# A change to a kernel

A Trainium2 kernel in Tile. Each change is traced through the code before it is run; then its result is given, and at the end why.

## The inputs

From the reference program:

~~~python
kernel_name = 'mk_decoder_preln_d4_seqx_r8_5da453'
~~~

The reference program's inputs, by name, type and shape:

~~~text
x: float32 [32, 128, 128]
ctx_1024: float32 [32, 128, 128]
mask_BxS2_ik0: int32 [32, 128]
mask_BxSxS2_fk0: float32 [32, 128, 128]
L0_attn_in_proj_w: float32 [800, 128]
L0_attn_conv_w: float32 [512, 4]
L0_attn_conv_b: float32 [512]
L0_attn_dt_bias: float32 [32]
L0_attn_A_log: float32 [32]
L0_attn_D_skip: float32 [32]
L0_attn_norm_w: float32 [256]
L0_attn_out_proj_w: float32 [128, 256]
L0_attn_ln_w: float32 [128]
L0_attn_ln_b: float32 [128]
L0_xattn_Wq1: float32 [128, 512]
L0_xattn_Wk1: float32 [128, 512]
L0_xattn_Wv1: float32 [128, 512]
L0_xattn_Wk2: float32 [128, 512]
L0_xattn_Wv2: float32 [128, 512]
L0_xattn_Wo: float32 [512, 128]
L0_xattn_bo: float32 [128]
L0_ffn_gate_w: float32 [16, 128]
L0_ffn_gate_bias: float32 [16]
L0_ffn_Wg: float32 [16, 64, 128]
L0_ffn_Wu: float32 [16, 64, 128]
L0_ffn_Wd: float32 [16, 128, 64]
L0_ffn_Ws_g: float32 [128, 128]
L0_ffn_Ws_u: float32 [128, 128]
L0_ffn_Ws_d: float32 [128, 128]
L1_attn_Wc_down: float32 [128, 64]
L1_attn_Wq_up: float32 [64, 128]
L1_attn_Wkv_up: float32 [64, 16]
L1_attn_Wc_proj: float32 [128, 128]
L1_xattn_Wq: float32 [128, 128]
L1_xattn_bq: float32 [128]
L1_xattn_Wk: float32 [128, 128]
L1_xattn_bk: float32 [128]
L1_xattn_Wv: float32 [128, 128]
L1_xattn_bv: float32 [128]
L1_xattn_Wo: float32 [128, 128]
L1_xattn_bo: float32 [128]
L1_ffn_rw1: float32 [128, 128]
L1_ffn_rb1: float32 [128]
L1_ffn_rw2: float32 [128, 8]
L1_ffn_rb2: float32 [8]
L1_ffn_ew1: float32 [8, 128, 256]
L1_ffn_eb1: float32 [8, 256]
L1_ffn_ew2: float32 [8, 256, 128]
L1_ffn_eb2: float32 [8, 128]
L2_attn_wq: float32 [128, 128]
L2_attn_bq: float32 [128]
L2_attn_wk: float32 [128, 128]
L2_attn_bk: float32 [128]
L2_attn_wv: float32 [128, 128]
L2_attn_bv: float32 [128]
L2_xattn_wq: float32 [128, 128]
L2_xattn_wk: float32 [128, 128]
L2_xattn_wv: float32 [128, 128]
L2_xattn_fc_w: float32 [128, 128]
L2_xattn_fc_b: float32 [128]
L2_xattn_rel_table: float32 [511, 16]
L2_ffn_Wr: float32 [128, 8]
L2_ffn_Wu: float32 [7, 128, 512]
L2_ffn_Wg: float32 [7, 128, 512]
L2_ffn_Wd: float32 [7, 512, 128]
L2_ffn_Wu_s: float32 [128, 512]
L2_ffn_Wg_s: float32 [128, 512]
L2_ffn_Wd_s: float32 [512, 128]
L3_attn_key_param: float32 [1, 32, 128]
L3_attn_Wq: float32 [128, 128]
L3_attn_bq: float32 [128]
L3_attn_Wk: float32 [128, 128]
L3_attn_bk: float32 [128]
L3_attn_Wv: float32 [128, 128]
L3_attn_bv: float32 [128]
L3_attn_Wo: float32 [128, 128]
L3_attn_bo: float32 [128]
L3_xattn_Wout: float32 [128, 128]
L3_xattn_bout: float32 [128]
L3_ffn_weight_q: int8 [128, 128]
L3_ffn_weight_scale: float32 [128]
L3_ffn_bias: float32 [128]
~~~

## The kernel

This version passes the check below.

~~~python
from contextlib import ExitStack
import numpy as np
import concourse.bacc as bacc
import concourse.bass as bass
import concourse.tile as tile
from concourse import mybir
from concourse.bass_utils import run_bass_kernel_spmd
F32 = mybir.dt.float32
BF16 = mybir.dt.bfloat16
I32 = mybir.dt.int32
I8 = mybir.dt.int8
AF = mybir.ActivationFunctionType
ALU = mybir.AluOpType
AX = mybir.AxisListType
PSUM = bass.MemoryType.PSUM
B, S, D = 32, 128, 128
G = 8
J = 4
UNIT = 1536
EPS = 1e-5
NEG = -(2.0**99)
class Columns:
    def __init__(self):
        self.at, self.parts, self.n = {}, [], 0
    def add(self, name, a):
        a = np.asarray(a)
        assert a.ndim == 2 and a.shape[0] <= 128, (name, a.shape)
        self.at[name] = (a.shape[0], self.n, a.shape[1])
        self.parts.append(a)
        self.n += a.shape[1]
    def array(self, rows=128):
        out = np.zeros((rows, self.n), np.float32)
        for a, (r, c, n) in zip(self.parts, self.at.values()):
            out[:r, c : c + n] = a
        return out
    def view(self, t, name, rows=None):
        r, c, n = self.at[name]
        return t[0 : rows or r, c : c + n]
def constants():
    p = np.arange(128)
    c = Columns()
    c.add("ident", np.eye(128))
    c.add("flip", np.eye(128)[::-1])
    c.add("upper", (p[:, None] <= p[None, :]) * 1.0)
    c.add("lower", (p[None, :] < p[:, None]) * 1.0)
    c.add("causal", np.where(p[None, :] > p[:, None], NEG, 0.0))
    c.add("hm4", ((p[:, None] % 32) // 8 == np.arange(4)[None, :]) * 1.0)
    c.add("hm16", (p[:, None] // 8 == np.arange(16)[None, :]) * 1.0)
    c.add("m4", (p[:, None] // 32 == np.arange(4)[None, :]) * 1.0)
    c.add("invk", np.broadcast_to(1.0 / np.arange(1, 33), (128, 32)))
    for e in (4, 8, 16):
        i = np.arange(e)
        c.add(f"tri{e}", np.broadcast_to(((i[None, :] < i[:, None]) * 1.0).reshape(1, -1), (128, e * e)))
    c.add("ones", np.ones((128, 128)))
    c.add("nhalf", np.full((128, 4), -0.5))
    return c
def split(w):
    n = w.shape[0] // 128
    return w.reshape(n, 128, -1).transpose(1, 0, 2).reshape(128, -1)
def layout(i):
    first, small, rows, wide = Columns(), Columns(), Columns(), Columns()
    w = i["L0_attn_in_proj_w"].T
    first.add("zd", np.concatenate([w[:, :256], w[:, 768:]], 1))
    first.add("xbc", w[:, 256:768])
    first.add("out", split(i["L0_attn_out_proj_w"].T))
    first.add("cw", split(i["L0_attn_conv_w"]))
    first.add("cb", split(i["L0_attn_conv_b"][:, None]))
    for name in ("A_log", "D_skip", "norm_w", "ln_w", "ln_b"):
        wide.add("m_" + name, i["L0_attn_" + name][None])
    wide.add("gate_bias", i["L0_ffn_gate_bias"][None])
    wide.add("qscale", i["L3_ffn_weight_scale"][None])
    wide.add("qbias", i["L3_ffn_bias"][None])
    rows.add("zd", np.concatenate([np.zeros(256, np.float32), i["L0_attn_dt_bias"]])[None])
    for name in ("L0_xattn_bo", "L1_xattn_bv", "L1_xattn_bo", "L1_ffn_rb2", "L2_attn_bv", "L2_xattn_fc_b",
                 "L3_attn_bv", "L3_attn_bo", "L3_xattn_bout"):
        rows.add(name, i[name][None])
    small.add("a1_down", i["L1_attn_Wc_down"])
    small.add("a1_q", i["L1_attn_Wq_up"])
    small.add("a1_k", np.tile(i["L1_attn_Wkv_up"][:, :8], (1, 16)))
    small.add("a1_v", i["L1_attn_Wkv_up"][:, 8:])
    small.add("a1_o", i["L1_attn_Wc_proj"])
    for name in ("Wq", "Wk", "Wv", "Wo"):
        small.add("x1_" + name, i["L1_xattn_" + name].T)
        small.add("a3_" + name, i["L3_attn_" + name])
    for name in ("wq", "wk", "wv"):
        small.add("a2_" + name, i["L2_attn_" + name].T)
        small.add("x2_" + name, i["L2_xattn_" + name].T)
    small.add("x2_fc", i["L2_xattn_fc_w"].T)
    small.add("f2_Wr", i["L2_ffn_Wr"])
    small.add("a3_kp", i["L3_attn_key_param"][0].T)
    small.add("x3_W", i["L3_xattn_Wout"].T)
    for name in ("L1_xattn_bq", "L1_xattn_bk", "L2_attn_bq", "L2_attn_bk", "L3_attn_bq", "L3_attn_bk", "L1_ffn_rb1"):
        small.add(name, i[name][:, None])
    small.add("f1_eb1", split(i["L1_ffn_eb1"].reshape(-1)[:, None]))
    small.add("f1_eb2", i["L1_ffn_eb2"])
    small.add("f1_rw1", i["L1_ffn_rw1"])
    small.add("f1_rw2", i["L1_ffn_rw2"])
    small.add("f0_gate", i["L0_ffn_gate_w"].T)
    small.add("f0_sg", i["L0_ffn_Ws_g"].T)
    small.add("f0_su", i["L0_ffn_Ws_u"].T)
    small.add("f0_sd", i["L0_ffn_Ws_d"].T)
    units = []
    def unit(*parts):
        n = sum(a.shape[1] for a in parts)
        units.append(np.concatenate([*parts, np.zeros((128, UNIT - n), np.float32)], 1))
    unit(i["L0_xattn_Wq1"], i["L0_xattn_Wk1"], i["L0_xattn_Wk2"])
    unit(i["L0_xattn_Wv1"], i["L0_xattn_Wv2"], split(i["L0_xattn_Wo"]))
    unit(i["L0_ffn_Wg"].transpose(2, 0, 1).reshape(128, 1024))
    unit(i["L0_ffn_Wu"].transpose(2, 0, 1).reshape(128, 1024))
    unit(split(i["L0_ffn_Wd"].transpose(0, 2, 1).reshape(1024, 128)))
    up = i["L1_ffn_ew1"].transpose(1, 0, 2).reshape(128, 2048)
    down = split(i["L1_ffn_ew2"].reshape(2048, 128))
    unit(up[:, :1024])
    unit(up[:, 1024:], down[:, :512])
    unit(down[:, 512:])
    for e in range(7):
        unit(i["L2_ffn_Wu"][e], i["L2_ffn_Wg"][e], split(i["L2_ffn_Wd"][e]))
    unit(i["L2_ffn_Wu_s"], i["L2_ffn_Wg_s"], split(i["L2_ffn_Wd_s"]))
    return first, small, wide, rows, np.concatenate(units, 1)
def program(ctx, tc, cols, x, ctxt, mask, drop, dfirst, dsmall, dwide, drows, dunits, dconst, drel, dwq, out):
    nc = tc.nc
    V, A, P, T, SY = nc.vector, nc.scalar, nc.gpsimd, nc.tensor, nc.sync
    cfirst, csmall, cwide, crows, cconst = cols
    const = ctx.enter_context(tc.tile_pool(name="const", bufs=1))
    units = ctx.enter_context(tc.tile_pool(name="units", bufs=6))
    big = ctx.enter_context(tc.tile_pool(name="big", bufs=1))
    mid = ctx.enter_context(tc.tile_pool(name="mid", bufs=1))
    sm = ctx.enter_context(tc.tile_pool(name="sm", bufs=4))
    pp = ctx.enter_context(tc.tile_pool(name="pp", bufs=6, space=PSUM))
    def ps(shape=(128, 512), dtype=F32):
        return pp.tile(list(shape), dtype, tag="ps", name="ps", bufs=6)
    def acc(shape=(128, 512)):
        return pp.tile(list(shape), F32, tag="acc", name="acc", bufs=2)
    def gbig(shape=(128, 2048)):
        return big.tile(list(shape), F32, tag="gbig", name="gbig", bufs=3)
    def bbig(shape=(128, 2048)):
        return big.tile(list(shape), F32, tag="bbig", name="bbig", bufs=4)
    def gmid(shape=(128, 512), dtype=F32):
        return mid.tile(list(shape), dtype, tag="gmid", name="gmid", bufs=7)
    def bmid(shape=(128, 512)):
        return mid.tile(list(shape), F32, tag="bmid", name="bmid", bufs=5)
    def small(*shape):
        return sm.tile([128, *shape], F32, tag=f"s{int(np.prod(shape))}", name="s")
    def mm(o, lhsT, rhs, start=True, stop=True):
        T.matmul(o, lhsT=lhsT, rhs=rhs, start=start, stop=stop)
    def flat(t):
        return t.rearrange("p a b -> p (a b)")
    def bc(ap, axis, n):
        ap = ap.unsqueeze(axis)
        shape = list(ap.shape)
        shape[axis] = n
        return ap.to_broadcast(shape)
    turn = [0]
    def evac(o, p):
        turn[0] ^= 1
        if turn[0]:
            A.copy(o, p)
        else:
            V.tensor_copy(o, p)
    cs = const.tile([128, cconst.n], F32, name="cs")
    SY.dma_start(out=cs, in_=dconst)
    K = {n: cconst.view(cs, n) for n in cconst.at}
    ident = K["ident"]
    xg = []
    for i in range(G):
        t = const.tile([128, J, D], F32, name=f"x{i}")
        SY.dma_start(out=t, in_=x[i * J : i * J + J].rearrange("b s d -> s b d"))
        xg.append(t)
        if i == 0:
            w0 = units.tile([128, cfirst.n], F32, tag="unit", name="w0")
            A.dma_start(out=w0, in_=dfirst)
            ww = const.tile([128, cwide.n], F32, name="ww")
            A.dma_start(out=ww, in_=dwide.to_broadcast([128, cwide.n]))
            wr = const.tile([1, crows.n], F32, name="wr")
            A.dma_start(out=wr, in_=drows)
    ws = const.tile([128, csmall.n], F32, name="ws")
    A.dma_start(out=ws, in_=dsmall)
    W0 = {n: cfirst.view(w0, n) for n in cfirst.at}
    WW = {n: cwide.view(ww, n, 128) for n in cwide.at}
    WR = {n: crows.view(wr, n) for n in crows.at}
    W = {n: csmall.view(ws, n) for n in csmall.at}
    U = {}
    def load_units(*which):
        for u in which:
            t = units.tile([128, UNIT], F32, tag="unit", name=f"u{u}") if u < 14 else gbig((128, UNIT))
            SY.dma_start(out=t, in_=dunits[:, u * UNIT : (u + 1) * UNIT])
            U[u] = t
    ones1 = K["ones"][0:1, :]
    identb = const.tile([128, 128], BF16, name="identb")
    V.tensor_copy(identb, ident)
    ctxT = [const.tile([128, 512], F32, name=f"ctxT{i}") for i in range(G)]
    def load_ctx(i):
        t = gmid((128, J, D))
        SY.dma_start(out=t, in_=ctxt[i * J : i * J + J].rearrange("b s d -> s b d"))
        return t
    def transposed(t, o, e=None):
        p = ps()
        for j in range(J):
            T.transpose(p[:, j * 128 : (j + 1) * 128], t[:, j, :], ident)
        (e or evac)(o, p)
        return o
    def norm(src, o):
        st, mv, rs = small(J, 6), small(J, 2), small(J)
        for j in range(J):
            V.bn_stats(st[:, j, :], src[:, j, :])
        for j in range(J):
            V.bn_aggr(mv[:, j, :], st[:, j, :])
        P.tensor_scalar(rs, mv[:, :, 1], EPS, None, ALU.add)
        P.tensor_tensor(rs, rs, K["nhalf"], ALU.pow)
        for j in range(J):
            V.tensor_scalar(o[:, j, :], src[:, j, :], mv[:, j, 0:1], rs[:, j : j + 1], ALU.subtract, ALU.mult)
    def layernorm(i):
        xn = mid.tile([128, J, D], F32, tag="xn", name="xn", bufs=2)
        norm(xg[i], xn)
        xnT = mid.tile([128, 512], F32, tag="xnT", name="xnT", bufs=2)
        transposed(xn, xnT, A.copy)
        return xn, xnT
    def add_x(i, p):
        V.tensor_tensor(xg[i], xg[i], p, ALU.add)
    def add_out(i, oT):
        o = bmid()
        evac(o, oT)
        p = ps((128, J, 128))
        for j in range(J):
            T.transpose(p[:, j, :], o[:, j * 128 : (j + 1) * 128], ident)
        add_x(i, p)
    def first_k(v, e, k):
        tile_of = bmid if e < 16 else bbig
        gt, eq = tile_of((128, J, e, e)), tile_of((128, J, e, e))
        other, own = bc(v, 2, e), bc(v, 3, e)
        V.tensor_tensor(gt, other, own, ALU.is_gt)
        V.tensor_tensor(eq, other, own, ALU.is_equal)
        tri = bc(K[f"tri{e}"], 1, J).rearrange("p a (i j) -> p a i j", i=e)
        V.tensor_tensor(eq, eq, tri, ALU.mult)
        V.tensor_tensor(gt, gt, eq, ALU.add)
        rank, sel = small(J, e), small(J, e)
        V.tensor_reduce(rank, gt, AX.X, ALU.add)
        V.tensor_scalar(sel, rank, k - 0.5, None, ALU.is_lt)
        return sel
    def by_expert(cw, e):
        p = ps()
        for j in range(J):
            T.transpose(p[0:e, j * 128 : (j + 1) * 128], cw[:, j, :], ident)
        o = gmid((e, 512))
        V.tensor_copy(o, p[0:e, :])
        return o
    def expand_keys(kT):
        o = gbig((128, J, 4, 128))
        hm = bc(bc(K["hm4"], 1, J), 3, 128)
        V.tensor_tensor(o, bc(kT.rearrange("p (j k) -> p j k", j=J), 2, 4), hm, ALU.mult)
        return o
    def values_tile():
        o = mid.tile([128, J, 16, 9], F32, tag="val", name="val", bufs=2)
        P.memset(o[:, :, :, 8:9], 1.0)
        return o
    def attention16(i, qT, keys, values, scale, extra, wo, bo):
        yT_ps = acc()
        for j in range(J):
            nm = small(16)
            pr = bbig((128, 16, 128))
            for r in range(4):
                s = ps((128, 4, 128))
                rows = slice(32 * r, 32 * r + 32)
                mm(s, qT[rows, j * 128 : (j + 1) * 128], keys[rows, j], True, extra is None)
                if extra is not None:
                    lhsT, rhs = extra(j, r)
                    mm(s, lhsT, rhs, False, True)
                m = nm[:, 4 * r : 4 * r + 4]
                V.tensor_reduce(m, s, AX.X, ALU.max)
                V.tensor_tensor(pr[:, 4 * r : 4 * r + 4, :], s, bc(m, 2, 128), ALU.subtract)
            A.activation(pr, pr, AF.Exp, scale=scale)
            prT = bbig((128, 16, 128))
            for r in range(4):
                t = ps((128, 4, 128))
                for h in range(4):
                    T.transpose(t[:, h, :], pr[:, 4 * r + h, :], ident)
                A.copy(prT[:, 4 * r : 4 * r + 4, :], t)
            o = ps((128, 16, 9))
            for h in range(16):
                mm(o[:, h, :], prT[:, h, :], values(j, h))
            rec = small(16, 1)
            V.reciprocal(rec, o[:, :, 8:9])
            y = bmid((128, 16, 8))
            V.tensor_tensor(y, o[:, :, 0:8], rec.to_broadcast([128, 16, 8]), ALU.mult)
            T.transpose(yT_ps[:, j * 128 : (j + 1) * 128], y.rearrange("p a b -> p (a b)"), ident)
        yT = gmid()
        evac(yT, yT_ps)
        project(i, yT, wo, bo)
    def project(i, yT, wo, bo):
        p = ps((128, J, 128))
        for j in range(J):
            mm(p[:, j, :], yT[:, j * 128 : (j + 1) * 128], wo, True, bo is None)
            if bo is not None:
                mm(p[:, j, :], ones1, bo, False, True)
        add_x(i, p)
    def linearT(w, src, bias=None, scale=1.0):
        p = ps()
        mm(p, w, src)
        o = gmid()
        if bias is not None:
            A.activation(o, p, AF.Identity, bias=bias)
        else:
            A.mul(o, p, scale)
        return o
    def head_values(src, w, bv):
        v = values_tile()
        p = ps((128, J, 16, 8))
        for j in range(J):
            o = p[:, j].rearrange("p h e -> p (h e)")
            mm(o, src[:, j * 128 : (j + 1) * 128], w, True, bv is None)
            if bv is not None:
                mm(o, ones1, bv, False, True)
        for j in range(J):
            evac(v[:, j, :, 0:8], p[:, j])
        return v
    def layer0():
        na = const.tile([128, 32], F32, name="na")
        A.activation(na, WW["m_A_log"], AF.Exp)
        V.tensor_scalar(na, na, -1.0, None, ALU.mult)
        for i in range(G):
            xn, xnT = layernorm(i)
            zs = gbig((128, J, 256))
            dt, dA = small(J, 32), small(J, 32)
            for j in range(J):
                p = ps()
                mm(p[:, 0:288], xnT[:, j * 128 : (j + 1) * 128], W0["zd"], True, False)
                mm(p[:, 0:288], ones1, WR["zd"], False, True)
                A.activation(zs[:, j, :], p[:, 0:256], AF.Silu)
                A.activation(dt[:, j, :], p[:, 256:288], AF.Tanh, scale=0.5)
            V.tensor_scalar(dt, dt, 0.0495, 0.0505, ALU.mult, ALU.add)
            P.tensor_tensor(dA, dt, bc(na, 1, J), ALU.mult)
            conv = []
            for c in range(4):
                p = ps()
                mm(p, W0["xbc"][:, c * 128 : (c + 1) * 128], xnT)
                pad = mid.tile([128, J, 131], F32, tag="val", name="pad", bufs=2)
                P.memset(pad[:, :, 0:3], 0.0)
                A.copy(pad[:, :, 3:131], p.rearrange("p (j s) -> p j s", j=J))
                o = gmid((128, J, 128))
                w = W0["cw"][:, 4 * c : 4 * c + 4]
                V.tensor_scalar(o, pad[:, :, 3:131], w[:, 3:4], W0["cb"][:, c : c + 1], ALU.mult, ALU.add)
                for k in range(3):
                    V.scalar_tensor_tensor(o, pad[:, :, k : k + 128], w[:, k : k + 1], o, ALU.mult, ALU.add)
                A.activation(o, o, AF.Silu)
                conv.append(o)
            op = acc((128, J, 128))
            for j in range(J):
                p = ps((128, 256))
                for c in range(2):
                    T.transpose(p[:, c * 128 : (c + 1) * 128], conv[c][:, j, :], ident)
                xh = bmid((128, 32, 8))
                A.copy(xh.rearrange("p h e -> p (h e)"), p)
                xdt = bmid((128, 32, 8))
                P.tensor_tensor(xdt, xh, bc(dt[:, j, :], 2, 8), ALU.mult)
                P.tensor_tensor(xh, xh, bc(WW["m_D_skip"], 2, 8), ALU.mult)
                cb_ps = ps((128, 128))
                mm(cb_ps, conv[2][:, j, :], conv[3][:, j, :])
                cbm = small(128)
                V.tensor_tensor(cbm, cb_ps, K["upper"], ALU.mult)
                y_ps = ps((128, 32, 8))
                for half in range(2):
                    heads = slice(16 * half, 16 * half + 16)
                    ra = bbig((128, 16, 128))
                    P.tensor_tensor(ra, bc(dA[:, j, heads], 2, 128), bc(K["upper"], 1, 16), ALU.mult)
                    m = bbig((128, 16, 128))
                    for r in range(4):
                        seg = ps((128, 4, 128))
                        mm(seg, K["lower"], ra[:, 4 * r : 4 * r + 4, :])
                        A.activation(m[:, 4 * r : 4 * r + 4, :], seg, AF.Exp)
                    V.tensor_tensor(m, m, bc(cbm, 1, 16), ALU.mult)
                    for h in range(16):
                        mm(y_ps[:, 16 * half + h, :], m[:, h, :], xdt[:, 16 * half + h, :])
                y = bmid((128, 256))
                V.tensor_tensor(y, flat(y_ps), flat(xh), ALU.add)
                V.tensor_tensor(y, y, zs[:, j, :], ALU.mult)
                ms, sq = small(1), bmid((128, 256))
                A.activation(sq, y, AF.Square, accum_out=ms)
                P.tensor_scalar(ms, ms, 1.0 / 256, 1e-5, ALU.mult, ALU.add)
                P.tensor_tensor(ms, ms, K["nhalf"][:, 0:1], ALU.pow)
                V.scalar_tensor_tensor(y, y, ms, WW["m_norm_w"], ALU.mult, ALU.mult)
                t = ps((128, 2, 128))
                for c in range(2):
                    T.transpose(t[:, c, :], y[:, c * 128 : (c + 1) * 128], ident)
                yT = bmid((128, 2, 128))
                A.copy(yT, t)
                for c in range(2):
                    mm(op[:, j, :], yT[:, c, :], W0["out"][:, c * 128 : (c + 1) * 128], c == 0, c == 1)
            ln = bmid((128, J, 128))
            norm(op, ln)
            P.tensor_tensor(ln, ln, bc(WW["m_ln_w"], 1, J), ALU.mult)
            P.tensor_tensor(ln, ln, bc(WW["m_ln_b"], 1, J), ALU.add)
            P.tensor_tensor(xn, xn, ln, ALU.add)
            P.tensor_tensor(xg[i], xg[i], xn, ALU.add)
    def layer1():
        ua, ub = U[0], U[1]
        for i in range(G):
            c_sb = load_ctx(i)
            transposed(c_sb, ctxT[i])
            xn, xnT = layernorm(i)
            qT = gbig((128, 4, 512))
            kT = [gbig((128, 2, J, 256)) for _ in range(2)]
            for c in range(4):
                block = slice(c * 128, (c + 1) * 128)
                for n, src in ((0, xnT), (1, xnT), (2, ctxT[i])):
                    p = ps()
                    mm(p, ua[:, n * 512 : (n + 1) * 512][:, block], src)
                    if n == 0:
                        evac(qT[:, c, :], p)
                    else:
                        evac(kT[c // 2][:, c % 2, :, (n - 1) * 128 : n * 128], p.rearrange("p (j k) -> p j k", j=J))
            op = acc((128, J, 128))
            for j in range(J):
                cols_j = slice(j * 128, (j + 1) * 128)
                v = mid.tile([128, 2, 8, 65], F32, tag="val", name="v", bufs=2)
                P.memset(v[:, :, :, 64:65], 1.0)
                for n, src in ((0, xnT), (1, ctxT[i])):
                    p = ps()
                    mm(p, src[:, cols_j], ub[:, n * 512 : (n + 1) * 512])
                    evac(v[:, n, :, 0:64], p.rearrange("p (h e) -> p h e", h=8))
                nm = small(8)
                pr = bbig((128, 8, 256))
                for bank in range(4):
                    s = ps((128, 2, 256))
                    heads = [4 * (bank // 2) + bank % 2 + 2 * n for n in range(2)]
                    for n, h in enumerate(heads):
                        rows = slice(64 * (h % 2), 64 * (h % 2) + 64)
                        c = h // 2
                        mm(s[:, n, :], qT[rows, c, cols_j], kT[c // 2][rows, c % 2, j, :])
                    m = nm[:, 2 * bank : 2 * bank + 2]
                    V.tensor_reduce(m, s, AX.X, ALU.max)
                    V.tensor_scalar(m, m, -0.125, None, ALU.mult)
                    for n, h in enumerate(heads):
                        A.activation(pr[:, h, :], s[:, n, :], AF.Exp, bias=m[:, n : n + 1], scale=0.125)
                prT = bbig((128, 8, 2, 128))
                for r in range(4):
                    t = ps((128, 2, 2, 128))
                    for n in range(4):
                        T.transpose(t[:, n // 2, n % 2, :], pr[:, 2 * r + n // 2, (n % 2) * 128 : (n % 2) * 128 + 128], ident)
                    V.tensor_copy(prT[:, 2 * r : 2 * r + 2], t)
                o = bmid((128, 8, 64))
                for half in range(2):
                    po = ps((128, 4, 65))
                    for n in range(4):
                        h = 4 * half + n
                        for kb in range(2):
                            mm(po[:, n, :], prT[:, h, kb, :], v[:, kb, h, :], kb == 0, kb == 1)
                    rec = small(4, 1)
                    V.reciprocal(rec, po[:, :, 64:65])
                    V.tensor_tensor(o[:, 4 * half : 4 * half + 4, :], po[:, :, 0:64], rec.to_broadcast([128, 4, 64]), ALU.mult)
                t = ps((128, 4, 128))
                of = flat(o)
                for c in range(4):
                    T.transpose(t[:, c, :], of[:, c * 128 : (c + 1) * 128], ident)
                oT = bmid((128, 4, 128))
                evac(oT, t)
                for c in range(4):
                    mm(op[:, j, :], oT[:, c, :], ub[:, 1024 + c * 128 : 1152 + c * 128], c == 0, False)
                mm(op[:, j, :], ones1, WR["L0_xattn_bo"], False, True)
            add_x(i, op)
    def layer2():
        wg, wu, wd = U[2], U[3], U[4]
        pick = gbig((16, 16, 64))
        V.tensor_copy(pick, bc(ident[0:16, 0:16], 2, 64))
        for i in range(G):
            xn, xnT = layernorm(i)
            lg = ps((128, J, 16))
            for j in range(J):
                mm(lg[:, j, :], xnT[:, j * 128 : (j + 1) * 128], W["f0_gate"])
            sc, sf = small(J, 16), small(J, 16)
            A.activation(sc, lg, AF.Tanh, scale=0.5)
            V.tensor_scalar(sc, sc, 0.5, 0.5, ALU.mult, ALU.add)
            V.tensor_tensor(sf, sc, bc(WW["gate_bias"], 1, J), ALU.add)
            s4 = sf.rearrange("p j (g e) -> p (j g) e", e=4)
            pairs, gs = small(J * 4, 6), small(J, 4)
            V.tensor_tensor(pairs[:, :, 0:3], s4[:, :, 0:3], s4[:, :, 1:4], ALU.add)
            V.tensor_tensor(pairs[:, :, 3:5], s4[:, :, 0:2], s4[:, :, 2:4], ALU.add)
            V.tensor_tensor(pairs[:, :, 5:6], s4[:, :, 0:1], s4[:, :, 3:4], ALU.add)
            V.tensor_reduce(gs.rearrange("p j g -> p (j g)"), pairs, AX.X, ALU.max)
            gm = first_k(gs, 4, 2)
            V.tensor_scalar(gm, gm, 1.0, -NEG, ALU.subtract, ALU.mult)
            V.tensor_tensor(s4, s4, bc(gm.rearrange("p j g -> p (j g)"), 2, 4), ALU.add)
            sel = first_k(sf, 16, 4)
            V.tensor_tensor(sel, sel, sc, ALU.mult)
            tot = small(J)
            V.tensor_reduce(tot, sel, AX.X, ALU.add)
            V.tensor_scalar(tot, tot, 1e-20, None, ALU.add)
            V.reciprocal(tot, tot)
            V.tensor_scalar(tot, tot, 2.5, None, ALU.mult)
            V.tensor_tensor(sel, sel, bc(tot, 2, 16), ALU.mult)
            cwT = by_expert(sel, 16)
            oT = acc()
            for c in range(9):
                block = slice(c * 128, (c + 1) * 128)
                ph, pu = ps(), ps()
                mm(ph, wg[:, block] if c < 8 else W["f0_sg"], xnT)
                mm(pu, wu[:, block] if c < 8 else W["f0_su"], xnT)
                h = bmid()
                A.activation(h, ph, AF.Silu)
                V.tensor_tensor(h, h, pu, ALU.mult)
                if c < 8:
                    pw = ps()
                    mm(pw, flat(pick[:, 2 * c : 2 * c + 2, :]), cwT)
                    V.tensor_tensor(h, h, pw, ALU.mult)
                mm(oT, wd[:, block] if c < 8 else W["f0_sd"], h, c == 0, c == 8)
            P.tensor_tensor(xg[i], xg[i], xn, ALU.add)
            add_out(i, oT)
    def layer3():
        cm = const.tile([128, 4, 128], BF16, name="cm")
        V.tensor_copy(cm, bc(K["causal"], 1, 4))
        for i in range(G):
            xn, xnT = layernorm(i)
            p = ps()
            mm(p[0:64, :], W["a1_down"], xnT)
            lat = gmid((64, 512))
            A.copy(lat, p[0:64, :])
            qT = linearT(W["a1_q"], lat)
            keys = expand_keys(linearT(W["a1_k"], lat))
            v = mid.tile([128, J, 9], F32, tag="v9", name="v9", bufs=2)
            P.memset(v[:, :, 8:9], 1.0)
            pv = ps((128, J, 8))
            for j in range(J):
                mm(pv[:, j, :], lat[:, j * 128 : (j + 1) * 128], W["a1_v"])
            V.tensor_copy(v[:, :, 0:8], pv)
            attention16(i, qT, keys, lambda j, h: v[:, j, :], 8**-0.5, lambda j, r: (identb, cm), W["a1_o"], None)
    def layer4():
        for i in range(G):
            mi = gmid((128, J * S), I32)
            SY.dma_start(out=mi, in_=mask[i * J : i * J + J].rearrange("b s -> (b s)").unsqueeze(0).to_broadcast([128, J * S]))
            mb = gmid((128, J * S), BF16)
            V.tensor_scalar(mb, mi, 0.0, -1e20, ALU.is_equal, ALU.mult)
            xn, xnT = layernorm(i)
            qT = linearT(W["x1_Wq"], xnT, W["L1_xattn_bq"])
            keys = expand_keys(linearT(W["x1_Wk"], ctxT[i], W["L1_xattn_bk"]))
            v = head_values(ctxT[i], W["x1_Wv"], WR["L1_xattn_bv"])
            def extra(j, r):
                return identb, bc(mb[:, j * S : (j + 1) * S], 1, 4)
            attention16(i, qT, keys, lambda j, h: v[:, j, h, :], 8**-0.5, extra, W["x1_Wo"], WR["L1_xattn_bo"])
    def layer5():
        ups = [U[5][:, e * 128 : (e + 1) * 128] for e in range(8)] + [U[6][:, e * 128 : (e + 1) * 128] for e in range(8)]
        downs = [U[6][:, 1024 + e * 128 : 1152 + e * 128] for e in range(4)]
        downs += [U[7][:, e * 128 : (e + 1) * 128] for e in range(12)]
        for i in range(G):
            xn, xnT = layernorm(i)
            p = ps()
            mm(p, W["f1_rw1"], xnT)
            hT = gmid()
            A.activation(hT, p, AF.Silu, bias=W["L1_ffn_rb1"])
            lg = ps((128, J, 8))
            for j in range(J):
                mm(lg[:, j, :], hT[:, j * 128 : (j + 1) * 128], W["f1_rw2"], True, False)
                mm(lg[:, j, :], ones1, WR["L1_ffn_rb2"], False, True)
            l, m = small(J, 8), small(J)
            V.tensor_copy(l, lg)
            sel = first_k(l, 8, 2)
            V.tensor_reduce(m, l, AX.X, ALU.max)
            V.tensor_tensor(l, l, bc(m, 2, 8), ALU.subtract)
            A.activation(l, l, AF.Exp)
            V.tensor_tensor(sel, sel, l, ALU.mult)
            V.tensor_reduce(m, sel, AX.X, ALU.add)
            V.reciprocal(m, m)
            V.tensor_tensor(sel, sel, bc(m, 2, 8), ALU.mult)
            wT = by_expert(sel, 8)
            oT = acc()
            for e in range(8):
                pw = ps()
                mm(pw, bc(ident[0:8, e], 1, 128), wT)
                for c in range(2 * e, 2 * e + 2):
                    ph = ps()
                    mm(ph, ups[c], xnT)
                    h = bmid()
                    A.activation(h, ph, AF.Silu, bias=W["f1_eb1"][:, c : c + 1])
                    V.tensor_tensor(h, h, pw, ALU.mult)
                    mm(oT, downs[c], h, c == 0, False)
            mm(oT, W["f1_eb2"], wT, False, True)
            P.tensor_tensor(xg[i], xg[i], xn, ALU.add)
            add_out(i, oT)
    def softmax1(s, scale):
        m, rec = small(J), small(J)
        pr = bmid((128, J, 128))
        V.tensor_reduce(m, s, AX.X, ALU.max)
        V.tensor_tensor(pr, s, bc(m, 2, 128), ALU.subtract)
        A.activation(pr, pr, AF.Exp, scale=scale)
        V.tensor_reduce(rec, pr, AX.X, ALU.add)
        V.reciprocal(rec, rec)
        return pr, rec
    def layer6():
        for i in range(G):
            xn, xnT = layernorm(i)
            qT = linearT(W["a2_wq"], xnT, W["L2_attn_bq"])
            kT = linearT(W["a2_wk"], xnT, W["L2_attn_bk"])
            pv = ps((128, J, 128))
            s = ps((128, J, 128))
            for j in range(J):
                cols_j = slice(j * 128, (j + 1) * 128)
                mm(pv[:, j, :], xnT[:, cols_j], W["a2_wv"], True, False)
                mm(pv[:, j, :], ones1, WR["L2_attn_bv"], False, True)
                mm(s[:, j, :], qT[:, cols_j], kT[:, cols_j])
            v = gmid((128, J, 128))
            A.copy(v, pv)
            pr, rec = softmax1(s, 128**-0.5)
            prT = bmid()
            transposed(pr, prT, A.copy)
            o = ps((128, J, 128))
            for j in range(J):
                mm(o[:, j, :], prT[:, j * 128 : (j + 1) * 128], v[:, j, :])
            for j in range(J):
                V.scalar_tensor_tensor(xg[i][:, j, :], o[:, j, :], rec[:, j : j + 1], xg[i][:, j, :], ALU.mult, ALU.add)
    def layer7():
        rel = gbig((128, 16, 128))
        SY.dma_start(out=rel, in_=bass.AP(drel.tensor, 0, [[1, 128], [255, 16], [1, 128]]))
        for i in range(G):
            xn, xnT = layernorm(i)
            qT = linearT(W["x2_wq"], xnT, scale=8**-0.5)
            keys = expand_keys(linearT(W["x2_wk"], ctxT[i]))
            v = head_values(ctxT[i], W["x2_wv"], None)
            attention16(i, qT, keys, lambda j, h: v[:, j, h, :], 1.0,
                        lambda j, r: (K["flip"], rel[:, 4 * r : 4 * r + 4, :]), W["x2_fc"], WR["L2_xattn_fc_b"])
    def layer8():
        for i in range(G):
            xn, xnT = layernorm(i)
            lg = ps((128, J, 8))
            for j in range(J):
                mm(lg[:, j, :], xnT[:, j * 128 : (j + 1) * 128], W["f2_Wr"])
            l, m = small(J, 8), small(J)
            V.tensor_reduce(m, lg, AX.X, ALU.max)
            V.tensor_tensor(l, lg, bc(m, 2, 8), ALU.subtract)
            A.activation(l, l, AF.Exp)
            V.tensor_reduce(m, l, AX.X, ALU.add)
            V.reciprocal(m, m)
            V.tensor_tensor(l, l, bc(m, 2, 8), ALU.mult)
            sel = first_k(l, 8, 1)
            V.tensor_scalar(l, l, 2.0, None, ALU.mult)
            V.tensor_tensor(sel, sel, l, ALU.mult)
            wT = by_expert(sel, 8)
            oT = acc()
            for e in range(8):
                w = U[8 + e]
                if e < 7:
                    pw = ps()
                    mm(pw, bc(ident[0:8, e], 1, 128), wT)
                    xe = bmid()
                    V.tensor_tensor(xe, xnT, pw, ALU.mult)
                else:
                    xe = xnT
                for c in range(4):
                    block = slice(c * 128, (c + 1) * 128)
                    pu, ph = ps(), ps()
                    mm(pu, w[:, 0:512][:, block], xe)
                    mm(ph, w[:, 512:1024][:, block], xnT)
                    h = bmid()
                    A.activation(h, ph, AF.Silu)
                    V.tensor_tensor(h, h, pu, ALU.mult)
                    mm(oT, w[:, 1024:1536][:, block], h, e == 0 and c == 0, e == 7 and c == 3)
            add_out(i, oT)
    def layer9():
        p = ps()
        mm(p[:, 0:32], W["a3_Wk"], W["a3_kp"])
        kf = const.tile([128, 32], F32, name="kf")
        A.activation(kf, p[:, 0:32], AF.Identity, bias=W["L3_attn_bk"])
        kb = const.tile([128, 16, 32], F32, name="kb")
        V.tensor_tensor(kb, bc(kf, 1, 16), bc(K["hm16"], 2, 32), ALU.mult)
        kf4 = const.tile([128, 4, 32], F32, name="kf4")
        V.tensor_copy(kf4, bc(kf, 1, 4))
        p = ps((128, 128))
        mm(p, flat(kf4), W["a3_Wv"], True, False)
        mm(p, ones1, WR["L3_attn_bv"], False, True)
        vb = const.tile([128, 4, 4, 8], F32, name="vb")
        for c in range(4):
            V.tensor_tensor(vb[:, c], p[:, 32 * c : 32 * c + 32].rearrange("p (h e) -> p h e", h=4), bc(K["m4"], 2, 8), ALU.mult)
        keep = units.tile([128, 64, 32], BF16, tag="unit", name="keep")
        P.memset(keep, 1.0)
        P.memset(keep[:, :, 0:1], 0.0)
        for i in range(G):
            xn, xnT = layernorm(i)
            qT = linearT(W["a3_Wq"], xnT, W["L3_attn_bq"])
            z = gbig((128, J, 512))
            for j in range(J):
                p = ps()
                mm(p, qT[:, j * 128 : (j + 1) * 128], flat(kb))
                A.mul(z[:, j, :], p, 8**-0.5)
            cur = flat(z)
            k = 2
            while k <= 32:
                jump = k // 2
                mirrored = True
                while jump >= 1:
                    nxt = bbig()
                    if mirrored:
                        a, b = (t.rearrange("p (n k) -> p n k", k=k) for t in (cur, nxt))
                        lo, lo2 = a[:, :, 0:jump], b[:, :, 0:jump]
                        hi, hi2 = (backwards(t[:, :, jump:k]) for t in (a, b))
                        mirrored = False
                    else:
                        a, b = (t.rearrange("p (n t k) -> p n t k", t=2, k=jump) for t in (cur, nxt))
                        lo, lo2, hi, hi2 = a[:, :, 0, :], b[:, :, 0, :], a[:, :, 1, :], b[:, :, 1, :]
                    V.tensor_tensor(lo2, lo, hi, ALU.max)
                    V.tensor_tensor(hi2, lo, hi, ALU.min)
                    cur = nxt
                    jump //= 2
                k *= 2
            cum = bbig()
            V.tensor_tensor_scan(cum, flat(keep), cur, 0.0, ALU.mult, ALU.add)
            c3 = cum.rearrange("p (n k) -> p n k", k=32)
            V.scalar_tensor_tensor(c3, c3, -1.0, bc(K["invk"], 1, 64), ALU.add, ALU.mult)
            tau = small(64)
            V.tensor_reduce(tau, c3, AX.X, ALU.max)
            z3 = flat(z).rearrange("p (n k) -> p n k", k=32)
            V.tensor_tensor(z3, z3, bc(tau, 2, 32), ALU.subtract)
            yT_ps = acc()
            for c in range(4):
                t = ps()
                for j in range(J):
                    T.transpose(t[:, j * 128 : (j + 1) * 128], z[:, j, c * 128 : (c + 1) * 128], ident)
                aT = bmid()
                A.activation(aT, t, AF.Relu)
                mm(yT_ps[32 * c : 32 * c + 32, :], vb[:, c].rearrange("p h e -> p (h e)"), aT)
            yT = gmid()
            evac(yT, yT_ps)
            by = yT.rearrange("p (n l) -> p l n", l=16)
            rows = gbig((32, 16, 16, 8))
            for c in range(4):
                t = ps((32, 4, 128))
                for n in range(4):
                    T.transpose(t[:, n, :], by[:, 4 * c + n, :], ident)
                evac(rows[:, :, 4 * c : 4 * c + 4, :], t.rearrange("p l (h e) -> p h l e", h=16))
            t = ps((128, 16, J, 8))
            for h in range(16):
                T.transpose(t[:, h].rearrange("p j l -> p (j l)"), rows[:, h].rearrange("p l e -> p (l e)"), ident[0:32, 0:32])
            yT = gmid((128, J, 16, 8))
            for j in range(J):
                evac(yT[:, j], t[:, :, j])
            project(i, yT.rearrange("p j h l -> p (j h l)"), W["a3_Wo"], WR["L3_attn_bo"])
    def backwards(t):
        ap = [list(a) for a in t.ap]
        step, n = ap[-1]
        ap[-1] = [-step, n]
        return bass.AP(t.tensor, t.offset + step * (n - 1), ap)
    def layer10():
        for i in range(G):
            c_sb = load_ctx(i)
            dm = gmid((128, J, D))
            SY.dma_start(out=dm, in_=drop[i * J : i * J + J].rearrange("b q k -> q b k"))
            xn, xnT = layernorm(i)
            s = ps((128, J, 128))
            for j in range(J):
                cols_j = slice(j * 128, (j + 1) * 128)
                mm(s[:, j, :], xnT[:, cols_j], ctxT[i][:, cols_j])
            pr, rec = softmax1(s, 1.0 / 32)
            for j in range(J):
                V.scalar_tensor_tensor(pr[:, j, :], pr[:, j, :], rec[:, j : j + 1], dm[:, j, :], ALU.mult, ALU.mult)
            prT = bmid()
            transposed(pr, prT)
            o = ps()
            for j in range(J):
                cols_j = slice(j * 128, (j + 1) * 128)
                mm(o[:, cols_j], c_sb[:, j, :], prT[:, cols_j])
            yT = gmid()
            evac(yT, o)
            project(i, yT, W["x3_W"], WR["L3_xattn_bout"])
    def layer11():
        wq8 = const.tile([128, 32], I32, name="wq8")
        SY.dma_start(out=wq8, in_=dwq)
        wq = const.tile([128, 128], BF16, name="wq")
        V.tensor_copy(wq, wq8.bitcast(I8))
        rnd = 1.5 * 2.0**23
        for i in range(G):
            xn = mid.tile([128, J, D], F32, tag="xn", name="xn", bufs=2)
            norm(xg[i], xn)
            am, inv = small(J), small(J)
            V.tensor_reduce(am, xn, AX.X, ALU.max, apply_absolute_value=True)
            V.tensor_scalar(am, am, 1e-6, 1.0 / 127.0, ALU.max, ALU.mult)
            V.reciprocal(inv, am)
            q = bmid((128, J, D))
            for j in range(J):
                V.tensor_scalar(q[:, j, :], xn[:, j, :], inv[:, j : j + 1], 127.0, ALU.mult, ALU.min)
            V.tensor_scalar(q, q, -128.0, rnd, ALU.max, ALU.add)
            qb = mid.tile([128, J, D], BF16, tag="qb", name="qb", bufs=2)
            V.tensor_scalar(qb, q, rnd, None, ALU.subtract)
            t = ps((128, 512), BF16)
            for j in range(J):
                T.transpose(t[:, j * 128 : (j + 1) * 128], qb[:, j, :], identb)
            qT = mid.tile([128, 512], BF16, tag="qT", name="qT", bufs=2)
            A.copy(qT, t)
            p = ps((128, J, 128))
            o = bmid((128, J, D))
            for j in range(J):
                mm(p[:, j, :], qT[:, j * 128 : (j + 1) * 128], wq)
            for j in range(J):
                V.scalar_tensor_tensor(o[:, j, :], p[:, j, :], am[:, j : j + 1], WW["qscale"], ALU.mult, ALU.mult)
            P.tensor_tensor(o, o, bc(WW["qbias"], 1, J), ALU.add)
            P.tensor_tensor(xg[i], xg[i], o, ALU.add)
    layers = (layer0, layer1, layer2, layer3, layer4, layer5, layer6, layer7, layer8, layer9, layer10, layer11)
    loads = {0: (0, 1, 2, 3, 4), 1: (5,), 2: (6, 7), 3: (8, 9, 10), 6: (11, 12, 13), 8: (14, 15)}
    for n, layer in enumerate(layers):
        load_units(*loads.get(n, ()))
        layer()
    for i in range(G):
        SY.dma_start(out=out[i * J : i * J + J].rearrange("b s d -> s b d"), in_=xg[i])
def kernel(**inputs):
    i = {k: np.asarray(v) for k, v in inputs.items()}
    first, small, wide, rows, units = layout(i)
    const = constants()
    arrays = {
        "x": i["x"],
        "ctx": i["ctx_1024"],
        "mask": i["mask_BxS2_ik0"],
        "drop": i["mask_BxSxS2_fk0"],
        "first": first.array(),
        "small": small.array(),
        "wide": wide.array(1),
        "rows": rows.array(1),
        "units": units,
        "const": const.array(),
        "rel": i["L2_xattn_rel_table"][128:383].T,
        "wq": np.ascontiguousarray(i["L3_ffn_weight_q"].T).view(np.int32),
    }
    nc = bacc.Bacc("TRN2", target_bir_lowering=False, num_devices=1)
    sent, args = {}, []
    for name, a in arrays.items():
        a = np.ascontiguousarray(a)
        sent[f"in_{name}"] = a
        args.append(nc.dram_tensor(f"in_{name}", a.shape, mybir.dt.from_np(a.dtype), kind="ExternalInput").ap())
    args.append(nc.dram_tensor("out", (B, S, D), F32, kind="ExternalOutput").ap())
    with tile.TileContext(nc) as tc, ExitStack() as ctx:
        program(ctx, tc, (first, small, wide, rows, const), *args)
    r = run_bass_kernel_spmd(nc, [sent], core_ids=[0])
    return r.results[0]["out"]
~~~

## The check

Each version is built for the chip and then run in the instruction-level simulator with its race detector on. The run must end, and the outputs must be finite and agree with the reference within bounds. A version can fail by a data race, a semaphore race, a deadlock, NaN or inf, wrong values, a read of memory that it has not written, or a refusal by the build. The simulator fills memory that was never written with NaN and refuses most reads of bytes that still belong to an earlier tile. Tile gives a tile its slot at its first write; tiles of one tag take their slots in the order in which the code first writes them, while other ready work may be reordered; a deadlock over slots is found when the kernel is built. The race detector takes semaphore waits and drains, with what follows from them, as order. Queue order serves between TensorE's matmuls and transposes, except in the row-tile case below; on another engine it does not order a compute instruction's write after an earlier compute instruction's read, whatever the distance. It also counts as data races, when nothing orders them, two engines on one PSUM bank and 32-partition quadrant, reads included; two matmuls from different row tiles of one tiling mode into one bank and quadrant; and two Pool instructions in which different Q7 cores both read or both write the same 16 partitions, the cores being counted from each operand's start partition. A wait on an engine's compute instruction covers its earlier compute instructions. Most reads of SBUF or PSUM bytes last written under another tensor's name are refused, padding included.

## Change 1, to the kernel above

~~~diff
--- before.py
+++ after.py
@@ -71,7 +71,8 @@
     wide.add("qscale", i["L3_ffn_weight_scale"][None])
     wide.add("qbias", i["L3_ffn_bias"][None])
     rows.add("zd", np.concatenate([np.zeros(256, np.float32), i["L0_attn_dt_bias"]])[None])
-    for name in ("L0_xattn_bo", "L1_xattn_bv", "L1_xattn_bo", "L1_ffn_rb2", "L2_attn_bv", "L2_xattn_fc_b",
+    wide.add("x0_bo", i["L0_xattn_bo"][None])
+    for name in ("L1_xattn_bv", "L1_xattn_bo", "L1_ffn_rb2", "L2_attn_bv", "L2_xattn_fc_b",
                  "L3_attn_bv", "L3_attn_bo", "L3_xattn_bout"):
         rows.add(name, i[name][None])
     small.add("a1_down", i["L1_attn_Wc_down"])
@@ -250,7 +251,7 @@
         V.tensor_tensor(o, bc(kT.rearrange("p (j k) -> p j k", j=J), 2, 4), hm, ALU.mult)
         return o
     def values_tile():
-        o = mid.tile([128, J, 16, 9], F32, tag="val", name="val", bufs=2)
+        o = mid.tile([128, J, 16, 9], F32, tag="val", name="val", bufs=4)
         P.memset(o[:, :, :, 8:9], 1.0)
         return o
     def attention16(i, qT, keys, values, scale, extra, wo, bo):
@@ -333,7 +334,7 @@
             for c in range(4):
                 p = ps()
                 mm(p, W0["xbc"][:, c * 128 : (c + 1) * 128], xnT)
-                pad = mid.tile([128, J, 131], F32, tag="val", name="pad", bufs=2)
+                pad = mid.tile([128, J, 131], F32, tag="val", name="pad", bufs=4)
                 P.memset(pad[:, :, 0:3], 0.0)
                 A.copy(pad[:, :, 3:131], p.rearrange("p (j s) -> p j s", j=J))
                 o = gmid((128, J, 128))
@@ -408,54 +409,53 @@
                         evac(qT[:, c, :], p)
                     else:
                         evac(kT[c // 2][:, c % 2, :, (n - 1) * 128 : n * 128], p.rearrange("p (j k) -> p j k", j=J))
+            P.tensor_tensor(xg[i], xg[i], bc(WW["x0_bo"], 1, J), ALU.add)
             op = acc((128, J, 128))
             for j in range(J):
                 cols_j = slice(j * 128, (j + 1) * 128)
-                v = mid.tile([128, 2, 8, 65], F32, tag="val", name="v", bufs=2)
-                P.memset(v[:, :, :, 64:65], 1.0)
+                v = [mid.tile([128, 512], F32, tag="val", name="v", bufs=4) for _ in range(2)]
                 for n, src in ((0, xnT), (1, ctxT[i])):
                     p = ps()
                     mm(p, src[:, cols_j], ub[:, n * 512 : (n + 1) * 512])
-                    evac(v[:, n, :, 0:64], p.rearrange("p (h e) -> p h e", h=8))
-                nm = small(8)
+                    evac(v[n], p)
+                nm, den = small(8), small(8)
                 pr = bbig((128, 8, 256))
-                for bank in range(4):
-                    s = ps((128, 2, 256))
-                    heads = [4 * (bank // 2) + bank % 2 + 2 * n for n in range(2)]
-                    for n, h in enumerate(heads):
-                        rows = slice(64 * (h % 2), 64 * (h % 2) + 64)
-                        c = h // 2
-                        mm(s[:, n, :], qT[rows, c, cols_j], kT[c // 2][rows, c % 2, j, :])
-                    m = nm[:, 2 * bank : 2 * bank + 2]
-                    V.tensor_reduce(m, s, AX.X, ALU.max)
-                    V.tensor_scalar(m, m, -0.125, None, ALU.mult)
-                    for n, h in enumerate(heads):
-                        A.activation(pr[:, h, :], s[:, n, :], AF.Exp, bias=m[:, n : n + 1], scale=0.125)
+                for c2 in range(2):
+                    s = [ps((128, 2, 256)) for _ in range(2)]
+                    for c in (2 * c2, 2 * c2 + 1):
+                        for half in range(2):
+                            rows = slice(64 * half, 64 * half + 64)
+                            mm(s[half][:, c % 2], qT[rows, c, cols_j], kT[c // 2][rows, c % 2, j, :])
+                    for half in range(2):
+                        m = nm[:, 4 * c2 + 2 * half : 4 * c2 + 2 * half + 2]
+                        V.tensor_reduce(m, s[half], AX.X, ALU.max)
+                        V.tensor_scalar(m, m, -0.125, None, ALU.mult)
+                        for n in range(2):
+                            h = 4 * c2 + 2 * n + half
+                            A.activation(pr[:, h, :], s[half][:, n, :], AF.Exp, bias=m[:, n : n + 1], scale=0.125,
+                                         accum_out=den[:, h : h + 1])
+                rec = small(8)
+                V.reciprocal(rec, den)
                 prT = bbig((128, 8, 2, 128))
                 for r in range(4):
                     t = ps((128, 2, 2, 128))
                     for n in range(4):
                         T.transpose(t[:, n // 2, n % 2, :], pr[:, 2 * r + n // 2, (n % 2) * 128 : (n % 2) * 128 + 128], ident)
                     V.tensor_copy(prT[:, 2 * r : 2 * r + 2], t)
-                o = bmid((128, 8, 64))
-                for half in range(2):
-                    po = ps((128, 4, 65))
-                    for n in range(4):
-                        h = 4 * half + n
-                        for kb in range(2):
-                            mm(po[:, n, :], prT[:, h, kb, :], v[:, kb, h, :], kb == 0, kb == 1)
-                    rec = small(4, 1)
-                    V.reciprocal(rec, po[:, :, 64:65])
-                    V.tensor_tensor(o[:, 4 * half : 4 * half + 4, :], po[:, :, 0:64], rec.to_broadcast([128, 4, 64]), ALU.mult)
-                t = ps((128, 4, 128))
-                of = flat(o)
+                po, pb = ps((128, 4, 128)), ps((128, 4, 128))
                 for c in range(4):
-                    T.transpose(t[:, c, :], of[:, c * 128 : (c + 1) * 128], ident)
+                    for kb in range(2):
+                        for half in range(2):
+                            h = 2 * c + half
+                            mm(po[64 * half : 64 * half + 64, c], v[kb][:, h * 64 : h * 64 + 64], prT[:, h, kb, :], kb == 0, kb == 1)
+                for c in range(4):
+                    mm(pb[:, c], bc(rec[:, 2 * c : 2 * c + 2], 2, 64), ident)
+                rb = bmid((128, 4, 128))
+                A.copy(rb, pb)
                 oT = bmid((128, 4, 128))
-                evac(oT, t)
+                V.tensor_tensor(oT, po, rb, ALU.mult)
                 for c in range(4):
-                    mm(op[:, j, :], oT[:, c, :], ub[:, 1024 + c * 128 : 1152 + c * 128], c == 0, False)
-                mm(op[:, j, :], ones1, WR["L0_xattn_bo"], False, True)
+                    mm(op[:, j, :], oT[:, c, :], ub[:, 1024 + c * 128 : 1152 + c * 128], c == 0, c == 3)
             add_x(i, op)
     def layer2():
         wg, wu, wd = U[2], U[3], U[4]
~~~

### Trace

1. Hunks, in order.
 - `layout`: `x0_bo` (128 columns) is added to `wide`, and `L0_xattn_bo` leaves `rows`. This touches tiles `ww` and `wr`.
 - `values_tile`: tag `val` goes from `bufs=2` to 4.
 - layer 0 `pad`: same tag, 2 to 4.
 - layer 1: a Pool add of `WW["x0_bo"]` into `xg[i]`. `v` becomes two [128, 512] tiles of tag `val`, and the ones memset goes.
 - layer 1 scores: two `ps` tiles per `c2`, sums into `den` (tag `s8`), and `rec` as `small(8)`.
 - layer 1 output: `po` is computed transposed, `pb` broadcasts `rec` through TensorE, then `rb` and `oT` in `bmid`. The four transposes go, and so does the bias matmul into `op`.

2. Names and the bias. Is `L0_xattn_bo` still read from `WR`? Its only reader was the removed `mm(op[:, j, :], ones1, ...)`. `WW` views with 128 rows, and `dwide.to_broadcast([128, cwide.n])` fills every partition of `ww`, so `x0_bo` is written before use. `bc(WW["x0_bo"], 1, J)` is [128, 4, 128], the shape of `xg[i]`. All operands are SBUF fp32 starting at partition 0, so each Q7 core stays in its own 16 partitions and PSUM is untouched.

3. Could the bias reach the normalised input? `layernorm(i)` reads `xg[i]` through `bn_stats` and the `tensor_scalar` earlier in program order. The Pool write follows those reads as a tracked WAR between engines, and `add_x(i, op)` follows as RAW. The result is x + bo + attention, counted once instead of inside `op`. Each `op[:, j]` group now starts at c=0 and stops at c=3, and no matmul of the group is left over.

4. Space, in bytes per partition, each tile rounded to 32.
 - const: cs 4672, x 16384, ww 976×4 = 3904, wr 1192×4 = 4768, ws 12928, identb 256, ctxT 16384, na 128, cm 1024, kf 128, kb 2048, kf4 512, vb 512, wq8 128, wq 256. The sum is 64032.
 - units 6×6144 = 36864; gbig 24576; bbig 32768; gmid 14336; bmid 10240; xn and xnT 8192; v9 320; qb and qT 4096.
 - sm: s1, s4, s8, s16, s24, s32, s64, s96, s128 give 1536×4 = 6144.
 - val: the largest is now 4·16·9·4 = 2304, so 4×2304 = 9216, against 2×4160 = 8320 before.
 The total is 210784. The Trainium skill's SBUF page gives about 208 KiB usable, so about 2,000 remain. It fits; growth is 896 bytes, since `ww` and `wr` trade 512 each.

5. `val` slots. At j=0 `v[0]`, `v[1]` take two slots and at j=1 the other two. At j=2 `v[0]` waits for the `po` matmuls of j=0, which precede it in TensorE's program. No cycle. Every byte of `v[n]` is written by `evac(v[n], p)` with `p` [128, 512], so dropping the memset leaves no unwritten column.

6. Scores. With c2=0: c=0 half 0 writes `s[0][:, 0]` from rows 0–63; half 1 writes `s[1][:, 0]` from rows 64–127; c=1 fills index 1. With c2=1, c=2 and c=3 use `kT[1]`, indices 0 and 1. Do two row tiles meet in one bank? Each `ps` tile is 2·256·4 = 2048 bytes, exactly one bank, and each holds a single `half`. They do not. The second start in a bank clears bits of a group that was already one complete matmul, so no sum is lost.

7. Head index. `h = 4*c2 + 2*n + half` with n = c%2 equals 2c+half: c2=1, n=1, half=1 gives 7, which is c=3. `m` is `nm[:, 4*c2+2*half : +2]`: columns 0–1, 2–3, 4–5, 6–7, each matching its `s[half]`. VectorE's reduce and ScalarE's Exp read one bank, but the Exp takes its bias from `m`, so it is ordered after the reduce.

8. `den`. Does the accumulator output need a cleared start? Layer 0 gives `accum_out=ms` a fresh, unwritten tile, and this code does likewise, overwriting. Each Exp covers all 256 keys of one head, and columns 0–7 are all written: (c2=0, half=0) gives 0, 2; half=1 gives 1, 3; c2=1 gives 4 to 7. `V.reciprocal(rec, den)` depends on all eight. The entry at the row's maximum is exp(0)=1, so `den` is at least 1 and finite.

9. `s8` has 4 slots and per j uses nm, den, rec, beside `mv` of `norm`. In sequence nm0, den0, rec0, nm1, den1 (after nm0's Exps), rec1 (after den0's reciprocal), nm2 (after the pb matmuls of j=0). TensorE issues pb of j=0 before the scores of j=2, so each wait points backwards.

10. `po`. Lines: `mm(po[64 * half : 64 * half + 64, c], v[kb][:, h*64...], prT[:, h, kb, :], kb == 0, kb == 1)`. At c=0 the order is kb0/half0 start, kb0/half1 start, kb1/half0 add, kb1/half1 add. Two groups are open in one bank. Does the second start erase the first's bits? The Trainium skill's PSUM page puts the zero region at the bank times the quadrants written: half 0 writes quadrants 0–1, half 1 writes 2–3. The first group's bits survive. At c=1 a start clears bits over columns of c=0, which are finished, and data stays. At c=3 the same. All contract over 128 rows, so no different row tiles share the bank; the column tiles hold disjoint quadrants.

11. Values of `po`. `prT[:, h, kb, :]` is [key, query], from transposing `pr[:, h, kb*128...]`; `v[kb]` is [key, feature]. `po[64*half+d, c, q]` is therefore feature c·128+64·half+d, the layout the removed transposes gave, and `ub[:, 1024 + c*128 ...]` matches it.

12. `pb`. `bc(rec[:, 2c:2c+2], 2, 64)` is [128, 2, 64] with a zero last step, as stationary operand against `ident`: row m, column q gets `rec[q, 2c + m//64]`, which pairs with `po`. Is that operand legal? Stationary operands with a zero step occur at `bc(ident[0:8, e], 1, 128)`; three-dimensional ones without perf mode occur nowhere else in the text. The SBUF page describes an operand as a start and step/count pairs up to 4-D, with partitions from dim 0, which admits this pattern. Whether the builder also insists on two dimensions is not printed, so some doubt remains.

13. The merge. `A.copy(rb, pb)` moves one bank to SBUF; `V.tensor_tensor(oT, po, rb, ALU.mult)` has one PSUM input, as the PSUM page requires. `po` and `pb` are separate banks, and both reads wait for TensorE through tracked dependencies. `ps` has six slots: `s` pairs, `t` tiles, `po`, `pb` are freed by VectorE or ScalarE work that needs only earlier matmuls. `bmid` still uses two tiles per j.

14. Weighing. No fault has been found in the indices, bits, slots or bytes. The riskiest new access is the pair of interleaved groups in `po`, closed by `po[64 * half : 64 * half + 64, c]` keeping the halves in different quadrants. The three-dimensional stationary operand leaves a small chance of refusal, and the about 2,000 spare bytes a smaller one. The forecast is a pass.

Verdict before the run: it passes the check (chance of passing: 86 in 100).

### Result

The version was refused by the build.

~~~text
AssertionError: matmul: the stationary operand (lhsT) lowers to [[8, 128], [1, 2], [0, 64]], which must be a [K, M] pattern with exactly one free dimension (got 3 dims including the partition dim); slice or rearrange lhsT so its free dims merge (the compiler back end: "RHS AP can only have one free dimension")
  line 825, in kernel: program(ctx, tc, (first, small, wide, rows, const), *args)
  line 796, in program: layer()
  line 452, in layer1: mm(pb[:, c], bc(rec[:, 2 * c : 2 * c + 2], 2, 64), ident)
  line 146, in mm: T.matmul(o, lhsT=lhsT, rhs=rhs, start=start, stop=stop)
~~~

## Trying a fix

The message names the stationary operand of `mm(pb[:, c], bc(rec[:, 2 * c : 2 * c + 2], 2, 64), ident)`, a line that the change added. `rec` is `small(8)`, so its partition step is 8 over 128 partitions; the slice gives [1, 2] and `bc` appends [0, 64]. A step of 1 over a step of 0 cannot merge, so two free dimensions remain where one is allowed. Step 12 left this open. The repair has to supply a pattern with one free dimension and the same values. One matmul per head does: `bc(rec[:, 2 * c + half], 1, 64)` lowers to [[8, 128], [0, 64]], the form of the router's `bc(ident[0:8, e], 1, 128)`. It needs no extra tile. No other added stationary operand has two free dimensions.

~~~diff
--- before.py
+++ after.py
@@ -450,5 +450,6 @@
                             mm(po[64 * half : 64 * half + 64, c], v[kb][:, h * 64 : h * 64 + 64], prT[:, h, kb, :], kb == 0, kb == 1)
                 for c in range(4):
-                    mm(pb[:, c], bc(rec[:, 2 * c : 2 * c + 2], 2, 64), ident)
+                    for half in range(2):
+                        mm(pb[64 * half : 64 * half + 64, c], bc(rec[:, 2 * c + half], 1, 64), ident)
                 rb = bmid((128, 4, 128))
                 A.copy(rb, pb)
~~~

Each stationary operand now has one free dimension, and row m of half `half` receives `rec[q, 2 * c + half]`, matching `po`. Eight matmuls fill all 128 partitions and 512 columns of `pb`; the halves lie in different quadrants, and each group is complete in one matmul. All contract over 128 rows, so no row tiles mix. No tile or byte is added. What remains is a fault hidden later, most likely the interleaved groups in `po` or the narrow space margin of about 2,000 bytes. Chance of passing: 87 in 100.

The patched version passed the check.

The run confirms that one matmul per head gives an operand the build accepts and values within the bounds; the patched version was not run on a chip. The patch cures the fault and leaves the rest of the change as it was. It gives up the single matmul per `c`: `pb` now takes eight matmuls of 64 stationary columns per `j` in place of four of 128. No other printed place needs the mend.

## Why change 1 failed

The rule that decides the case comes from the assertion: `lhsT` must be a [K, M] pattern with exactly one free dimension. Before the change, the reciprocals in layer 1 were no operand of a matmul: `rec.to_broadcast([128, 4, 64])` was an operand of `V.tensor_tensor`, and the stationary operands there were plain slices with one free dimension.

On a chip. The build refuses this version, so no program exists and nothing reaches a chip.

The trace in hindsight. Step 12 stopped at the right line and went wrong there. It wrote that the SBUF page's operand of a start and step/count pairs up to 4-D "admits this pattern". That text describes how operands are encoded in general, and a general encoding does not settle what the build accepts as a stationary operand. The precedent named, `bc(ident[0:8, e], 1, 128)`, shows a zero step only in a single free dimension.

The printed code gave a hint before the run. Stationary operands that span several free dimensions of a tile are flattened: `flat(kf4)`, `flat(pick[:, 2 * c : 2 * c + 2, :])`, `vb[:, c].rearrange("p h e -> p (h e)")`. Moving operands may keep two free dimensions that do not merge, as in `bc(mb[:, j * S : (j + 1) * S], 1, 4)`. The new operand could be flattened only through a copy, or else split by head.

Step 14 then ranked the interleaved `po` groups as the riskiest access and this operand as a small chance. The sums of step 4 recount to the same 210784, and the patched version passes with the `po` loop unchanged.

To carry over. When a change passes a sliced, rearranged or broadcast view as `lhsT`, write out its step/count list and check that its free dimensions merge into one; a [1, 2], [0, 64] pair does not, and a moving operand with two free dimensions is no precedent.
